# A change to a kernel

A Trainium2 kernel in raw Bass. Each change is traced through the code before it is run; then its result is given, and at the end why.

## The kernel

This version passes the check below. Parts that the changes do not touch are left out, as marked.

~~~python
import numpy as np
import concourse.bass as bass
from concourse import mybir
from contextlib import ExitStack
F32 = mybir.dt.float32
BF16 = mybir.dt.bfloat16
I32 = mybir.dt.int32
U8 = mybir.dt.uint8
ACT = mybir.ActivationFunctionType
ALU = mybir.AluOpType
AX = mybir.AxisListType
P = 128
# ... lines 13 to 28 left out
        self.before = 0
# ... lines 30 to 178 left out
def load_constants(m, ctx):
# ... lines 180 to 207 left out
    for s in m.signals:
        s.before += {m.loaded: 32, m.tables_loaded: 0}.get(s, 2)
# ... lines 210 to 215 left out
class Norm:
# ... lines 217 to 252 left out
    def close(self, steps):
        m, t = self.m, self.tiles
        for s, n in ((m.row_stats, t), (m.row_moments, t), (m.var_eps, 2), (m.row_rstd, 2), (m.normed, t)):
            s.before += n * steps
# ... lines 257 to 386 left out
def l0_block_ffn(m):
# ... lines 388 to 392 left out
    NB, TOP, HC = 16, 4, 4
    LOW, CHOSEN = -3.0e38, 3.0e38
    T, BT = B * S, 512
    STEPS, TS = T // BT, BT // P
    with ExitStack() as ctx:
# ... lines 398 to 412 left out
        SPREAD = CHOICE + 2
# ... lines 414 to 649 left out
def pair_attention(m, tag, wq, wk, wv, wo, bo, bq=None, bk=None, bv=None, mask=None, mask_t=None, key_bias=None, follow=None):
# ... lines 651 to 663 left out
    XT, Q, K, V, MX, OT, ONT, OUT = range(8)
    jobs = []
    for b in range(B):
        if b == 0:
            jobs += [(-100, XT, 0, 0), (-99, Q, 0, 0)]
        elif b == 1:
            jobs += [(-14, XT, 1, 0), (-12, Q, 1, 0)]
        else:
            jobs += [(16 * b - 35, K, b, 0), (16 * b - 34, XT, b, 0), (16 * b - 32, Q, b, 0)]
        jobs += [(16 * b - 1, V, b, 0), (16 * b - 5, MX, b, 0), (16 * b + 2, MX, b, 1), (16 * b + 20, OT, b, 0),
                 (16 * b + 22, OT, b, 1), (16 * b + 24, ONT, b, 0), (16 * b + 25, OUT, b, 0)]
    jobs.sort()
    number = {j[1:]: n for n, j in enumerate(jobs)}
    filled_at = {h: job for h, *job in jobs}
# ... lines 678 to 680 left out
    with ExitStack() as ctx:
# ... lines 682 to 737 left out
        with nc.Block() as block:
# ... lines 739 to 831 left out
            def _(pool):
# ... lines 833 to 849 left out
                def split_keys(b):
                    pool.wait_ge(*is_drained(K, b, 0))
# ... lines 852 to 857 left out
                def split_queries(b):
                    pool.wait_ge(*is_drained(Q, b, 0))
# ... lines 860 to 907 left out
            def _(dve):
# ... lines 909 to 916 left out
                def scale(b):
                    dve.wait_ge(*m.row_rstd.after(min(b, 2) + 1))
                    if b >= 2:
                        dve.wait_ge(*is_filled(XT, b - 2, 0))
# ... lines 921 to 944 left out
                def add_output(b):
                    dve.wait_ge(*is_filled(OUT, b, 0))
# ... lines 947 to 955 left out
                dve.wait_ge(*is_drained(Q, 0, 0))
# ... lines 957 to 962 left out
                for t in range(-LEAD, LAST_SLOT + 1):
                    for j in range(2):
# ... lines 965 to 967 left out
                        job, b, n = filled_at.get(2 * t + j - 1, (None, 0, 0))
                        if job == OT:
                            normalise(b, n)
                        if job == OUT:
# ... lines 972 to 974 left out
                        if follow is not None:
                            at, offset = divmod(2 * t + j - FOLLOWED, 16)
                            if offset == 0 and 0 <= at < B - 1:
                                dve.wait_ge(*is_drained(OUT, at, 0))
                            if 0 <= at < B - 1:
                                follow.vector(dve, at, offset)
                dve.wait_ge(*m.misc_drained.after(len(jobs)))
# ... lines 982 to 986 left out
            def _(act):
# ... lines 988 to 999 left out
                def drain(job, b, half):
                    act.wait_ge(*is_filled(job, b, half))
                    drained = m.misc_drained.sem
                    if job == XT:
                        act.activation(xnT[b % 2][:], misc[:, 0:S], ACT.Copy).then_inc(drained, 1)
                    if job == Q:
                        if b >= 1:
                            act.wait_ge(*m.q_split.after(b))
                        if bq is None:
                            act.activation(q_all[:], misc[:, 0:S], ACT.Copy, scale=SC).then_inc(drained, 1)
                        else:
                            act.wait_ge(*m.ready_made.after(1))
                            act.activation(q_all[:], misc[:, 0:S], ACT.Identity, bias=bq_s[:, 0:1], scale=SC).then_inc(drained, 1)
                    if job == K:
                        if b >= 2:
                            act.wait_ge(*(m.k_split.after(b - 2) if b > 2 else first.all_split))
                        if bk is None:
                            act.activation(k_all, misc[:], ACT.Copy).then_inc(drained, 1)
                        else:
                            act.activation(k_all, misc[:], ACT.Identity, bias=bk_s[:, 0:1]).then_inc(drained, 1)
                    if job == V:
                        if b >= NV:
                            act.wait_ge(*m.pv_done.after(4 * (b - NV + 1)))
                        else:
                            act.wait_ge(*m.zeroed.after(2 * NV))
                        act.activation(v[b % NV][:].rearrange("p c (h w) -> p (c h) w", w=32)[:, :, 0:HD],
                                       misc[:].rearrange("p (n e) -> p n e", e=HD), ACT.Copy).then_inc(drained, 1)
                    if job == MX:
                        n = 2 * b + half
                        if n >= 2:
                            act.wait_ge(*landed(m.max_moved, n - 2, 32))
                        act.activation(mT[n % 2][:], misc[0:24, 0:S], ACT.Copy).then_inc(drained, 1)
                    if job == ONT:
                        act.activation(onT[:], misc[:, 0:S], ACT.Copy).then_inc(drained, 1)
                drain(XT, 0, 0)
                drain(Q, 0, 0)
# ... lines 1036 to 1040 left out
                for t in range(-LEAD, LAST_SLOT + 1):
                    for j in range(2):
# ... lines 1043 to 1047 left out
                        job, b, half = filled_at.get(2 * t + j - 1, (None, 0, 0))
                        if job not in (None, OT, OUT):
                            drain(job, b, half)
            @block.tensor
            def _(pe):
                def fill(job, b, half):
# ... lines 1054 to 1056 left out
                    if (job, b) == (XT, 1):
                        pe.wait_ge(*m.bo_spread.after(1))
                    if job == XT:
# ... lines 1060 to 1062 left out
                    if job == Q:
                        if b == 0:
                            pe.wait_ge(*m.qk_loaded.after(NQK))
                        pe.wait_ge(*is_drained(XT, b, 0))
                        ins = pe.matmul(misc[:, 0:S], wq_s[:], xnT[b % 2][:], start=True, stop=True)
                    if job == K:
                        pe.wait_ge(*ctx_landed(b))
                        ins = pe.matmul(misc[:], wk_s[:], ctx_of(b), start=True, stop=True)
                    if job == V:
# ... lines 1072 to 1086 left out
                    if job == OUT:
# ... lines 1088 to 1125 left out
                def outputs(group, c):
                    b, g = divmod(group, 4)
                    pe.wait_ge(*m.exp_done.after(2 * (2 * group + 1) + c // 2 + 1))
                    if c == 0:
                        if group:
                            pe.wait_ge(*m.pv_copied.after(group))
                        if g == 0:
                            pe.wait_ge(*is_drained(V, b, 0))
# ... lines 1134 to 1138 left out
                fill(XT, 0, 0)
                fill(Q, 0, 0)
                pe.wait_ge(*m.loaded.after(NLOAD))
                pe.wait_ge(*is_drained(Q, 0, 0))
# ... lines 1143 to 1161 left out
        for s, n in ((m.loaded, NLOAD), (m.qk_loaded, NQK), (m.row_stats, NT), (m.row_moments, NT), (m.var_eps, 3), (m.row_rstd, 3),
# ... lines 1163 to 1168 left out
                     (m.misc_filled, len(jobs)), (m.misc_drained, len(jobs)),
# ... lines 1170 to 1313 left out
class FirstLocal:
    SHIFT, TURN, QK, V = 0, 1, 2, 2 + 2 * TPB
    JOBS = V + TPB
# ... lines 1317 to 1343 left out
    def fill(self, pe, n, out, empty):
# ... lines 1345 to 1353 left out
                ins = pe.transpose(out[:, t * P:(t + 1) * P], self.hb[:, t, :], k["ident"])
            return ins
        if n == self.QK:
            pe.wait_ge(*m.local_loaded.after(48))
            pe.wait_ge(*empty(self.TURN))
        j, w = divmod(n - self.QK, 2) if n < self.V else (n - self.V, 2)
        return pe.matmul(out[:], self.hT[:, j * P:(j + 1) * P], self.wqkv[:, w * 512:(w + 1) * 512], start=True, stop=True)
    def drain(self, act, n, bank):
        if n == self.SHIFT:
            return act.activation(self.hb[:, :, D // 2:D], bank[:, 0:2 * TPB * D // 2].rearrange("p (t e) -> p t e", e=D // 2), ACT.Copy)
        if n == self.TURN:
            return act.activation(self.hT[:], bank[:], ACT.Copy)
        if n < self.V:
            j, w = divmod(n - self.QK, 2)
            return act.activation(self.qk[:, j, w].rearrange("p h e -> p (h e)"), bank[:], ACT.Copy)
        return act.activation(self.v[:, n - self.V, :], bank[:], ACT.Copy)
    def square(self, act, j, empty):
        for w in range(2):
            act.wait_ge(*empty(self.QK + 2 * j + w))
        act.activation(self.sq[j], self.qk[:, j].rearrange("p w h e -> p (w h e)"), ACT.Square).then_inc(self.m.local_squared.sem, 1)
    def power(self, pool, j):
        m, cols = self.m, slice(j * 2 * self.NH, (j + 1) * 2 * self.NH)
        pool.wait_ge(*m.local_squares_ready.after(j + 1))
        pool.tensor_tensor(self.rn[:, cols], self.ssc[:, cols], m.consts["minus_half"][:, 0:2 * self.NH], ALU.pow).then_inc(m.local_powers.sem, 1)
    def tables(self, dve):
        m, k, HD = self.m, self.m.consts, self.HD
        dve.wait_ge(*m.local_loaded.after(48))
        for w, (a, bb) in enumerate((("rot_qa", "rot_qb"), ("rot_ka", "rot_kb"))):
            sc = lambda lo, n: self.scales[:, w, lo:lo + n].unsqueeze(1).to_broadcast([P, TPB, n])
            fa = k[a].rearrange("p (t e) -> p t e", e=HD)
            fb = k[bb].rearrange("p (t e) -> p t e", e=HD)
            dve.tensor_tensor(self.ta[:, w], fa, sc(0, HD), ALU.mult).then_inc(m.local_tables.sem, 1)
            dve.tensor_tensor(self.tb[:, w, :, 0:32], fb[:, :, 0:32], sc(32, 32), ALU.mult).then_inc(m.local_tables.sem, 1)
            dve.tensor_tensor(self.tb[:, w, :, 32:64], fb[:, :, 32:64], sc(0, 32), ALU.mult).then_inc(m.local_tables.sem, 1)
    def copy_half(self, dve):
        dve.tensor_copy(self.hb[:, :, 0:D // 2], self.y[:, 0:2 * TPB, 0:D // 2]).then_inc(self.m.local_unshifted.sem, 1)
    def sum_squares(self, dve, j):
        m, NH = self.m, self.NH
        dve.wait_ge(*m.local_squared.after(j + 1))
        dve.tensor_reduce(self.ss[:, j, :], self.sq[j].rearrange("p (h e) -> p h e", e=self.HD), AX.X, ALU.add).then_inc(m.local_summed.sem, 1)
        dve.wait_ge(*m.local_summed.after(j + 1))
        dve.tensor_scalar(self.ssc[:, j * 2 * NH:(j + 1) * 2 * NH], self.ss[:, j, :], 1e-24, None, ALU.max).then_inc(m.local_squares_ready.sem, 1)
    def rotate(self, dve, j, empty):
        m, NH, HD = self.m, self.NH, self.HD
        dve.wait_ge(*m.local_tables.after(6))
        dve.wait_ge(*empty(self.QK + 2 * j + 1))
        dve.tensor_tensor(self.own[:, j], self.qk[:, j], self.ta[:, :, j, :].unsqueeze(2).to_broadcast([P, 2, NH, HD]), ALU.mult)\
            .then_inc(m.local_rotated.sem, 1)
        for w in range(2):
            for hf in range(2):
                to, of = slice(32 * hf, 32 * hf + 32), slice(32 - 32 * hf, 64 - 32 * hf)
                dve.tensor_tensor(self.other[j][:, w, :, to], self.qk[:, j, w, :, of], self.tb[:, w, j, to].unsqueeze(1).to_broadcast([P, NH, 32]),
                                  ALU.mult).then_inc(m.local_rotated.sem, 1)
    def normalise(self, dve, j):
        m, NH = self.m, self.NH
        flat = lambda t: t.rearrange("p w h e -> p (w h e)")
        dve.wait_ge(*m.local_rotated.after(5 * (j + 1)))
        dve.tensor_tensor(flat(self.own[:, j]), flat(self.own[:, j]), flat(self.other[j]), ALU.add).then_inc(m.local_added.sem, 1)
        dve.wait_ge(*m.local_added.after(j + 1))
        dve.wait_ge(*m.local_powers.after(j + 1))
        heads = self.own[:, j].rearrange("p w h e -> p (w h) e")
        dve.tensor_tensor(heads, heads, self.rn[:, j * 2 * NH:(j + 1) * 2 * NH].unsqueeze(2).to_broadcast([P, 2 * NH, self.HD]),
                          ALU.mult).then_inc(m.local_normed.sem, 1)
    def close(self):
        m = self.m
        for s, n in ((m.local_loaded, 48), (m.local_tables, 6), (m.local_unshifted, 1), (m.local_squared, TPB), (m.local_summed, TPB),
                     (m.local_squares_ready, TPB), (m.local_rotated, 5 * TPB), (m.local_added, TPB), (m.local_powers, TPB), (m.local_normed, TPB)):
            s.before += n
def wide_attention(m):
    nc, d, x, k = m.nc, m.dram, m.x, m.consts
    first = m.first_pairs
    local = m.local = FirstLocal(m, first)
    y = local.y
    hd, NG = 64, HEADS // 2
    ROUNDS = 2
    NC = NG // ROUNDS
    QB, KB = S // BLK, KV // BLK
    STEPS = ROUNDS * QB
    UNITS = 2 * STEPS
    RING = 2
# ... lines 1434 to 1451 stand in the diff
        return jobs
    before = [(XT, 0, 0), (Q, 0, 0), (Q, 0, 1)]
    steps = {(b, s): step_jobs(b, s) for b in range(B) for s in range(STEPS)}
    behind = [(LOCAL, B - 1, 6), (LOCAL, B - 1, 7), (OUT, B - 1, 0), (OUT, B - 1, 1)]
    jobs = before + [job for b in range(B) for s in range(STEPS) for job in steps[b, s]] + behind
    number = {job: n for n, job in enumerate(jobs)}
    with ExitStack() as ctx:
        sb = lambda name, shape, dt=F32: sbuf(m, ctx, f"{name}_l2x", shape, dt)
        st, mv = sb("st", [P, NT, 6]), sb("mv", [P, NT, 2])
        ve, rs = sb("ve", [P, NT]), sb("rs", [P, NT])
        out_st, out_mv = sb("out_st", [P, NT, 6]), sb("out_mv", [P, NT, 2])
        out_ve, out_rs = sb("out_ve", [P, NT]), sb("out_rs", [P, NT])
        xn = [sb(f"xn{u}", [P, TPB, D]) for u in range(2)]
        xnT = [sb(f"xnT{u}", [P, S]) for u in range(2)]
        wq, wk = first.wq, first.wk
        wo = sb("wo", [P, NG, D])
        bo = sb("bo", [P, D])
        key_u8 = sb("key_u8", [P, B * KV], U8)
        ctxT = [first.ctxT, sb("ctxT1", [P, KV])]
        q, kT, v = sb("q", [P, NG, S]), first.kT, first.values
        mask_b = [sb(f"mask_b{u}", [P, KV], BF16) for u in range(2)]
        nmax = sb("nmax", [P, 2, UNITS])
        sums = sb("sums", [P, ROUNDS, 2, QB])
        inv = sb("inv", [P, 2 * QB])
        spread = [sb(f"spread{r}", [P, 2 * QB, BLK]) for r in range(ROUNDS)]
        probs = [sb(f"probs{n}", [P, KV]) for n in range(4)]
        pT = [sb(f"pT{r}", [P, 2, KB, S]) for r in range(ROUNDS)]
        o = sb("o", [P, NG, S])
        scratch = [sb("scratch", [P, 2 * 512])[:], wq[:]]
        local.works_in(scratch, scratch)
        ring = [psum(m, ctx, f"ring{n}_l2x", [P, 512]) for n in range(RING)]
        s_ps = [psum(m, ctx, f"s_ps{n}_l2x", [P, KV]) for n in range(2)]
        pv_ps = psum(m, ctx, "pv_ps_l2x", [P, NC, 512])
        bank = lambda job: ring[number[job] % RING]
        fills = lambda job: m.filled[number[job] % RING].sem
        drains = lambda job: m.drained[number[job] % RING].sem
        free = lambda job: m.drained[number[job] % RING].after(number[job] // RING)
        full = lambda job: m.filled[number[job] % RING].after(number[job] // RING + 1)
        empty = lambda job: m.drained[number[job] % RING].after(number[job] // RING + 1)
        empty_local = lambda n: empty((LOCAL, B - 1, n))
        last_two = lambda of: sorted((job for job in of if job in number), key=lambda job: number[job])[-RING:]
        half = lambda f, b, r, n: [(f, b, i) for i in range(n * r // ROUNDS, n * (r + 1) // ROUNDS)]
        of_scores = lambda b, r: last_two(half(K, b, r, NG) + half(Q, b, r, NQ))
        of_values = lambda b, r: last_two(half(V, b, r, NV))
        def ahead(b, s):
            return (b, s + 1) if s + 1 < STEPS else (b + 1, 0)
        with nc.Block() as block:
            @block.sync
            def _(sp):
                def load_ctx(b):
                    sp.dma_start(ctxT[b % 2][:], d["ctxT"][:, b * KV:(b + 1) * KV]).then_inc(m.streamed[b % 2].sem, 16)
                sp.dma_start(key_u8[:], d["key_mask"][0].partition_broadcast(P)).then_inc(m.mask_landed[0].sem, 16)
                load_ctx(1)
                sp.dma_start(bo[:], d["L2_xattn_b_out"][0].partition_broadcast(P)).then_inc(m.bias_loaded.sem, 16)
                sp.dma_start(wo[:], d["L2_xattn_Wout"].rearrange("(g p) n -> p g n", p=P)).then_inc(m.loaded.sem, 16)
                for b in range(2, B):
                    if b > 2:
                        sp.wait_ge(*full((V, b - 2, NV - 1)))
                    load_ctx(b)
                local.load(sp, 0)
            @block.gpsimd
            def _(pool):
                def power(t0, t1, n):
                    pool.wait_ge(*m.var_eps.after(n))
                    pool.tensor_tensor(rs[:, t0:t1], ve[:, t0:t1], k["minus_half"][:, 0:t1 - t0], ALU.pow).then_inc(m.row_rstd.sem, 1)
                def add_bias(b):
                    pool.wait_ge(*m.normed.after(TPB * (b + 1)))
                    rows = x[:, TPB * b:TPB * (b + 1), :]
                    pool.tensor_tensor(rows, rows, bo[:].unsqueeze(1).to_broadcast([P, TPB, D]), ALU.add).then_inc(m.bias_added.sem, 1)
                def spread_inv(n):
                    pool.wait_ge(*m.sums_inverted.after(n + 1))
                    if n >= ROUNDS:
                        pool.wait_ge(*m.pv_done.after(n - 1))
                    pool.tensor_tensor(spread[n % ROUNDS][:], inv[:].unsqueeze(2).to_broadcast([P, 2 * QB, BLK]),
                                       k["eye32"].unsqueeze(1).to_broadcast([P, 2 * QB, BLK]), ALU.mult).then_inc(m.inv_spread.sem, 1)
                def out_power(b):
                    cols = slice(TPB * b, TPB * (b + 1))
                    pool.wait_ge(*m.out_eps.after(b + 1))
                    pool.tensor_tensor(out_rs[:, cols], out_ve[:, cols], k["minus_half"][:, 0:TPB], ALU.pow).then_inc(m.out_rstd.sem, 1)
# ... lines 1531 to 1546 left out
            def _(dve):
# ... lines 1548 to 1555 left out
                def scale(b):
                    dve.wait_ge(*m.row_rstd.after(1 if b == 0 else 2))
                    if b >= 2:
                        dve.wait_ge(*full((XT, b - 2, 0)))
                    for t in range(TPB * b, TPB * (b + 1)):
                        dve.tensor_scalar(xn[b % 2][:, t % TPB, :], x[:, t, :], mv[:, t, 0:1], rs[:, t:t + 1], ALU.subtract, ALU.mult)\
                            .then_inc(m.normed.sem, 1)
                def convert_mask(b):
                    if b >= 2:
                        dve.wait_ge(*m.max_ready.after(UNITS * (b - 1)))
                    dve.tensor_scalar(mask_b[b % 2][:], key_u8[:, b * KV:(b + 1) * KV], 0.0, -1e30, ALU.is_equal, ALU.mult)\
                        .then_inc(m.mask_ready.sem, 1)
                def maxima(b, s):
                    if s == 0:
                        dve.wait_ge(*m.mask_ready.after(b + 1))
                    for w in range(2):
                        n = 2 * s + w
                        dve.wait_ge(*m.scores_ready.after(UNITS * b + n + 1))
                        if UNITS * b + n >= 4:
                            dve.wait_ge(*m.turned.after(UNITS * b + n - 3))
                        dve.tensor_tensor_reduce(out=probs[n % 4][:], in0=s_ps[w][:], in1=mask_b[b % 2][:], scale=-1.0, scalar=3e38,
                                                 op0=ALU.add, op1=ALU.min, accum_out=nmax[:, b % 2, n:n + 1]).then_inc(m.max_ready.sem, 1)
                def turn_probs(b, s):
                    r, qb = divmod(s, QB)
                    n = ROUNDS * b + r
                    if qb == 0 and n >= ROUNDS:
                        dve.wait_ge(*m.pv_done.after(n - 1))
                    for w in range(2):
                        unit = 2 * s + w
                        dve.wait_ge(*m.probs_ready.after(UNITS * b + unit + 1))
                        dve.transpose(pT[r][:, w, :, BLK * qb:BLK * (qb + 1)], probs[unit % 4][:].rearrange("p (k t) -> p k t", t=BLK))\
                            .then_inc(m.turned.sem, 1)
                def invert_sums(n):
                    dve.wait_ge(*m.probs_ready.after(2 * QB * (n + 1)))
                    if n >= 1:
                        dve.wait_ge(*m.inv_spread.after(n))
                    dve.reciprocal(inv[:], sums[:, n % ROUNDS].rearrange("p w q -> p (w q)")).then_inc(m.sums_inverted.sem, 1)
                def normalise_outputs(n):
                    rows = o[:, NC * (n % ROUNDS):NC * (n % ROUNDS + 1), :]
                    dve.wait_ge(*m.inv_copied.after(n + 1))
                    dve.tensor_tensor(rows, pv_ps[:, :, 0:S], rows, ALU.mult).then_inc(m.pv_copied.sem, 1)
                def drain(job):
                    f, b, j = job
                    if f == OUT:
                        dve.wait_ge(*m.bias_added.after(b + 1))
                        dve.wait_ge(*full(job))
                        rows = x[:, TPB * b + j, :]
                        dve.tensor_tensor(rows, bank(job)[:, 0:D], rows, ALU.add).then_inc(drains(job), 1)
                def out_moments(b):
                    for j in range(TPB):
                        dve.wait_ge(*empty((OUT, b, j)))
                    for t in range(TPB * b, TPB * (b + 1)):
                        dve.bn_stats(out_st[:, t, :], x[:, t, :]).then_inc(m.out_stats.sem, 1)
                    dve.wait_ge(*m.out_stats.after(TPB * (b + 1)))
                    for t in range(TPB * b, TPB * (b + 1)):
                        dve.bn_aggr(out_mv[:, t, :], out_st[:, t, :]).then_inc(m.out_moments.sem, 1)
                    dve.wait_ge(*m.out_moments.after(TPB * (b + 1)))
                    cols = slice(TPB * b, TPB * (b + 1))
                    dve.tensor_scalar(out_ve[:, cols], out_mv[:, cols, 1], LN_EPS, None, ALU.add).then_inc(m.out_eps.sem, 1)
                def out_scale(b):
                    dve.wait_ge(*m.out_rstd.after(b + 1))
                    for t in range(TPB * b, TPB * (b + 1)):
                        dve.tensor_scalar(y[:, t, :], x[:, t, :], out_mv[:, t, 0:1], out_rs[:, t:t + 1], ALU.subtract, ALU.mult)\
                            .then_inc(m.out_normed.sem, 1)
                moments(0, TPB)
                scale(0)
                moments(TPB, NT)
                dve.memset(local.y_padded[:, 0:TPB, :], 0.0).then_inc(m.zeroed.sem, 1)
                dve.wait_ge(*m.mask_landed[0].after(16))
                convert_mask(0)
                maxima(0, 0)
                scale(1)
                for b in range(B):
                    for s in range(STEPS):
                        n = ROUNDS * b + s // QB
                        if ahead(b, s)[0] < B:
                            maxima(*ahead(b, s))
                        turn_probs(b, s)
                        if s % QB == 0 and n >= 2:
                            normalise_outputs(n - 2)
                        if s % QB == 0 and n >= 1:
# ... lines 1637 to 1643 stand in the diff
                        if s == 6 and b + 1 < B:
                            convert_mask(b + 1)
                        if s == 10 and b + 2 < B:
                            scale(b + 2)
                        if b + 1 == B and s == 9:
                            dve.wait_ge(*m.out_normed.after(2 * TPB))
                            local.copy_half(dve)
                            local.tables(dve)
                        if b + 1 == B and s == 14:
                            local.sum_squares(dve, 0)
                normalise_outputs(LAST - 1)
                invert_sums(LAST)
                dve.wait_ge(*m.scores_ready.after(UNITS * B))
                local.rotate(dve, 0, empty_local)
                local.sum_squares(dve, 1)
                local.rotate(dve, 1, empty_local)
                local.normalise(dve, 0)
                normalise_outputs(LAST)
                local.normalise(dve, 1)
                for job in behind:
                    drain(job)
                out_moments(B - 1)
                out_scale(B - 1)
            @block.scalar
            def _(act):
                def drain(job):
                    f, b, n = job
                    if f == OUT:
                        return
                    act.wait_ge(*full(job))
                    if f == XT:
                        ins = act.activation(xnT[b % 2][:], bank(job)[:, 0:S], ACT.Copy)
                    if f == Q:
                        ins = act.activation(q[:, 2 * n:2 * n + 2, :].rearrange("p g s -> p (g s)"), bank(job)[:], ACT.Copy, scale=hd ** -0.5)
                    if f == K:
                        ins = act.activation(kT[:, n, :], bank(job)[:], ACT.Copy)
                    if f == V:
                        ins = act.activation(first.place_values(n), bank(job)[:], ACT.Copy)
                    if f == LOCAL:
                        ins = local.drain(act, n, bank(job))
                    ins.then_inc(drains(job), 1)
                    if f == LOCAL and n in (local.QK + 1, local.QK + 3):
                        local.square(act, (n - local.QK) // 2, empty_local)
                def exponentials(b, s):
                    r, qb = divmod(s, QB)
                    if qb == 0 and ROUNDS * b + r >= ROUNDS:
                        act.wait_ge(*m.sums_inverted.after(ROUNDS * b + r - 1))
                    for w in range(2):
                        n = 2 * s + w
                        act.wait_ge(*m.max_ready.after(UNITS * b + n + 1))
                        act.activation(probs[n % 4][:], probs[n % 4][:], ACT.Exp, bias=nmax[:, b % 2, n:n + 1], scale=-1.0,
                                       accum_out=sums[:, r, w, qb:qb + 1]).then_inc(m.probs_ready.sem, 1)
                def copy_inv(n):
                    b, r = divmod(n, ROUNDS)
                    act.wait_ge(*m.pv_done.after(n + 1))
                    if b >= 1:
                        for j in range(TPB):
                            act.wait_ge(*full((OUT, b - 1, j)))
                    act.activation(o[:, NC * r:NC * (r + 1), :], pv_ps[:, :, S:2 * S], ACT.Copy).then_inc(m.inv_copied.sem, 1)
                for job in before:
                    drain(job)
                exponentials(0, 0)
                for b in range(B):
                    for s in range(STEPS):
# ... lines 1708 to 1717 stand in the diff
                copy_inv(LAST)
            @block.tensor
            def _(pe):
                def fill(job):
                    f, b, n = job
                    if f == XT:
                        pe.wait_ge(*m.normed.after(TPB * (b + 1)))
                    if f == Q and n == 0:
                        pe.wait_ge(*empty((XT, b, 0)))
                    if f == K and n == 0:
                        pe.wait_ge(*m.streamed[b % 2].after(16 * ((b - 1) // 2 + 1)))
                    if f == V:
                        r = n // (NV // ROUNDS)
                        if n % (NV // ROUNDS) == 0:
                            pe.wait_ge(*m.pv_done.after(ROUNDS * (b - 1) + r + 1))
                    if f == OUT and n == 0:
                        if b == 0:
                            pe.wait_ge(*m.loaded.after(16))
                        pe.wait_ge(*m.pv_copied.after(ROUNDS * (b + 1)))
                    if f == LOCAL and n == local.SHIFT:
                        pe.wait_ge(*m.out_normed.after(2 * TPB))
                    if number[job] >= RING:
                        pe.wait_ge(*free(job))
                    out = bank(job)
                    if f == LOCAL:
                        ins = local.fill(pe, n, out, empty_local)
                    if f == XT:
                        for j in range(TPB):
                            ins = pe.transpose(out[:, j * P:(j + 1) * P], xn[b % 2][:, j, :], k["ident"])
                    if f == Q:
                        for e in range(2):
                            g = 2 * n + e
                            ins = pe.matmul(out[:, e * S:(e + 1) * S], wq[:, g * P:(g + 1) * P], xnT[b % 2][:], start=True, stop=True)
                    if f == K:
                        ins = pe.matmul(out[:], wk[:, n * P:(n + 1) * P], ctxT[b % 2][:], start=True, stop=True)
                    if f == V:
                        ins = first.project_values(pe, n, out, ctxT[b % 2])
                    if f == OUT:
                        for g in range(NG):
                            ins = pe.matmul(out[:, 0:D], o[:, g, n * P:(n + 1) * P], wo[:, g, :], start=(g == 0), stop=(g == NG - 1))
                    ins.then_inc(fills(job), 1)
                def scores(b, s):
                    r, qb = divmod(s, QB)
                    if qb == 0:
                        for of in of_scores(b, r):
                            pe.wait_ge(*empty(of))
                    if (b, s) > (0, 0):
                        pe.wait_ge(*m.max_ready.after(UNITS * b + 2 * s))
                    for w in range(2):
                        rows = slice(hd * w, hd * (w + 1))
                        for c in range(NC):
                            g = NC * r + c
                            ins = pe.matmul(s_ps[w][BLK * c:BLK * (c + 1), :], q[rows, g, BLK * qb:BLK * (qb + 1)], kT[rows, g, :],
                                            start=True, stop=True)
                        ins.then_inc(m.scores_ready.sem, 1)
                def outputs(n, blocks):
                    b, r = divmod(n, ROUNDS)
                    for kb in blocks:
                        if kb == 0:
                            pe.wait_ge(*m.turned.after(2 * QB * (n + 1)))
                            if n:
                                pe.wait_ge(*m.pv_copied.after(n))
                            for of in of_values(b, r):
                                pe.wait_ge(*empty(of))
                        for c in range(NC):
                            for w in range(2):
                                pe.matmul(pv_ps[hd * w:hd * (w + 1), c, 0:S], v[BLK * c:BLK * (c + 1), r, kb, hd * w:hd * (w + 1)],
                                          pT[r][BLK * c:BLK * (c + 1), w, kb, :], start=(kb == 0), stop=(kb == KB - 1))
                    if blocks[-1] == KB - 1:
                        pe.wait_ge(*m.inv_spread.after(n + 1))
                        for c in range(NC):
                            for w in range(2):
                                ins = pe.matmul(pv_ps[hd * w:hd * (w + 1), c, S:2 * S], k["ones"][BLK * c:BLK * (c + 1), 0:hd],
                                                spread[r][BLK * c:BLK * (c + 1), QB * w:QB * (w + 1), :].rearrange("p q t -> p (q t)"),
                                                start=True, stop=True)
                        ins.then_inc(m.pv_done.sem, 1)
                for job in before:
                    fill(job)
                scores(0, 0)
                for b in range(B):
                    for s in range(STEPS):
# ... lines 1799 to 1801 left out
                        for job in steps[b, s]:
                            fill(job)
                        if n >= 1 and s % QB in blocks_of:
                            outputs(n - 1, blocks_of[s % QB])
# ... lines 1806 to 1808 left out
        for n in range(RING):
            for s in (m.filled[n], m.drained[n]):
                s.before += len(range(n, len(jobs), RING))
# ... lines 1812 to 1938 left out
def l1_bit_ffn(m):
# ... lines 1940 to 1942 left out
    STEPS = 4
# ... lines 1944 to 1947 left out
    with ExitStack() as ctx:
# ... lines 1949 to 1965 left out
        jobs = []
        for i in range(STEPS):
            jobs += [("hidden", TS * i + j) for j in range(TS)]
            lo = (VALUES if i < 2 else KEYS)[0] + TS * (i % 2)
            jobs += [("pairs", n) for n in range(lo, lo + TS)]
        number = {job: n for n, job in enumerate(jobs)}
        with nc.Block() as block:
# ... lines 1973 to 2059 left out
            def _(act):
# ... lines 2061 to 2083 left out
                def copy_pairs(i):
# ... lines 2085 to 2087 left out
                    for n in range(lo, lo + TS):
                        act.wait_ge(*m.filled[n % TS].after(n // TS + 1))
                        act.activation(pairs.place(jobs[n][1]), ring[n % TS][:], ACT.Copy).then_inc(m.drained[n % TS].sem, 1)
# ... lines 2091 to 2112 left out
            def _(pe):
# ... lines 2114 to 2129 left out
                def project_pairs(i):
# ... lines 2131 to 2133 left out
                    for n in range(lo, lo + TS):
                        free(n)
                        pairs.product(pe, jobs[n][1], ring[n % TS][:]).then_inc(m.filled[n % TS].sem, 1)
# ... lines 2137 to 2186 left out
        for s in m.filled[0:TS] + m.drained[0:TS]:
            s.before += len(jobs) // TS
# ... lines 2189 to 2204 left out
def local_attention(m, layer):
# ... lines 2206 to 2208 left out
    NG = NH // 2
# ... lines 2210 to 2212 left out
    QK = 0
    TURN = QK + 2 * TPB
    V = TURN + 2 * TPB
    LAST = V + TPB
    SUMS = LAST + 1
    SPREAD = SUMS + 1
    OUT = SPREAD + NG // 2
    GROUP = OUT + 1
    PER = GROUP + NG - 1
    STEPS = NH // 2
    due = [[QK, QK + 1, QK + 2, LAST],
           [TURN, TURN + 1, TURN + 2, TURN + 3, SUMS, GROUP],
           [SPREAD, SPREAD + 1, QK + 3, V, GROUP + 1],
           [V + 1, OUT, GROUP + 2]]
# ... lines 2227 to 2230 left out
    AHEAD_OF_LOOP = [(0, f) for f in range(TURN, V)] + [(1, f) for f in range(QK, TURN)]
    CHAIN = 3 * TPB
    with ExitStack() as ctx:
# ... lines 2234 to 2272 left out
        with nc.Block() as block:
# ... lines 2274 to 2320 left out
            def _(dve):
# ... lines 2322 to 2345 left out
                def drain(i, u, f, at):
                    if SPREAD <= f < OUT:
                        if f == SPREAD:
                            dve.wait_ge(*(ring.empty(*turn(i, u, LAST)) if i is not PAIRS else ring.empty(PAIRS, 0, 0)))
                        dve.wait_ge(*ring.full(*at))
                        g = 2 * (f - SPREAD)
                        og = o[1 - u][:, g:g + 2, :].rearrange("p g t -> p (g t)")
                        dve.tensor_tensor(og, ring.bank(*at[1:])[:], og, ALU.mult).then_inc(ring.drains(*at[1:]), 1)
                    if f == OUT:
                        dve.wait_ge(*ring.full(*at))
                        rows = m.y_padded[:, bass.ds(TPB * (2 * i + u), TPB), :]
                        dve.tensor_tensor(rows, ring.bank(*at[1:])[:, 0:TPB * D].rearrange("p (t d) -> p t d", d=D), rows, ALU.add)\
                            .then_inc(ring.drains(*at[1:]), 1)
# ... lines 2359 to 2377 left out
                def attend(i, u, left=2):
                    b = 2 * i + u
                    at = lambda f: turn(i, u, f)
                    for s in range(STEPS):
# ... lines 2382 to 2393 left out
                        if s == 2:
                            for f in range(SPREAD, OUT):
                                drain(i, u, f, turn(i, u, f))
                            if left >= 2:
                                normalise(b + 2, 0)
                        if s == 3:
# ... lines 2400 to 2402 left out
                            drain(i, u, OUT, turn(i, u, OUT))
# ... lines 2404 to 2409 left out
                for n, f in enumerate(range(LAST, GROUP)):
                    drain(PAIRS, 0, f, (PAIRS, 0, n))
            @block.scalar
            def _(act):
# ... lines 2414 to 2417 left out
                def drain(i, u, f, at, unused=False):
                    if unused:
                        act.wait_ge(*ring.full(*at))
                        act.sem_inc(ring.drains(*at[1:]), 1)
                        return
                    if QK <= f < TURN:
                        j, w = divmod(f - QK, 2)
                        act.wait_ge(*ring.full(*at))
                        act.activation(qk[:, j, w].rearrange("p h e -> p (h e)"), ring.bank(*at[1:])[:], ACT.Copy)\
                            .then_inc(ring.drains(*at[1:]), 1)
                    if TURN <= f < V and (f - TURN) % 2 == 0:
                        cols = slice((f - TURN) // 2 * P, ((f - TURN) // 2 + 1) * P)
                        act.wait_ge(*ring.full(*at))
                        act.activation(q[1 - u][:, :, cols], ring.bank(*at[1:])[:].rearrange("p (g t) -> p g t", t=P), ACT.Copy)\
                            .then_inc(ring.drains(*at[1:]), 1)
                    if TURN <= f < V and (f - TURN) % 2:
                        j = (f - TURN) // 2
                        act.wait_ge(*ring.full(*at))
                        act.activation(kT[1 - u][:, :, j * P:(j + 1) * P], ring.bank(*at[1:])[:].rearrange("p (g t) -> p g t", t=P), ACT.Copy)\
                            .then_inc(ring.drains(*at[1:]), 1)
                    if V <= f < LAST:
                        act.wait_ge(*ring.full(*at))
                        act.activation(v[1 - u][:, f - V, :], ring.bank(*at[1:])[:], ACT.Copy).then_inc(ring.drains(*at[1:]), 1)
                    if f == SUMS:
                        act.wait_ge(*ring.full(*at))
                        act.activation(invT[0:3 * HEADS, :], ring.bank(*at[1:])[0:3 * HEADS, 0:S], ACT.Copy).then_inc(ring.drains(*at[1:]), 1)
                    if f == LAST or f >= GROUP:
                        act.wait_ge(*ring.full(*at))
                        to = o[1 - u][:, NG - 1, :] if f == LAST else o[u][:, f - GROUP, :]
                        act.activation(to, ring.bank(*at[1:])[:, 0:S], ACT.Copy).then_inc(ring.drains(*at[1:]), 1)
                for b, f in AHEAD_OF_LOOP:
                    drain(-1, 1, f, prepared(b, f))
# ... lines 2450 to 2472 left out
                def attend(i, u, left=2):
                    b = 2 * i + u
                    for s in range(STEPS):
# ... lines 2476 to 2479 left out
                        for f in sooner:
                            drain(i, u, f, turn(i, u, f), unused=f < (LAST, TURN, 0)[left])
                        if s + 1 < STEPS or left >= 1:
                            exponentials(*ahead(i, u, s + 1))
                        for f in due[s][len(sooner):]:
                            if f in (QK, QK + 2) and left >= 2:
                                act.wait_ge(*m.rotated.after(4 * TPB * (b + 1) + 4 * (f // 2 + 1)))
                            drain(i, u, f, turn(i, u, f), unused=f < (LAST, TURN, 0)[left])
                            if f in (QK + 1, QK + 3) and left >= 2:
                                square(b + 2, (f - QK) // 2, lambda f: turn(i, u, f))
                            if f == V + 1 and left >= 1:
# ... lines 2491 to 2496 left out
                for n, f in enumerate(range(LAST, GROUP)):
                    drain(PAIRS, 0, f, (PAIRS, 0, n))
            @block.tensor
            def _(pe):
                def fill(i, u, f, at, prepares=None, unused=False):
# ... lines 2502 to 2514 left out
                    elif f < V:
# ... lines 2516 to 2522 left out
                    elif f < LAST:
                        j = f - V
# ... lines 2525 to 2533 left out
                    elif SPREAD <= f < OUT:
# ... lines 2535 to 2540 left out
                    elif f == OUT:
                        pe.wait_ge(*ring.free(*at))
                        pe.wait_ge(*(ring.empty(*turn(i, u, OUT - 1)) if i is not PAIRS else ring.empty(PAIRS, 0, OUT - 1 - LAST)))
# ... lines 2544 to 2570 left out
                for f in range(TURN, V):
# ... lines 2572 to 2592 left out
                def attend(i, u, left=2):
                    b = 2 * i + u
                    for s in range(STEPS):
                        if s + 1 == STEPS and left >= 1:
                            for f in range(TURN, V):
# ... lines 2598 to 2609 left out
                    for f in range(V, LAST):
# ... lines 2611 to 2625 left out
def gelu_ffn(m, layer, total=None):
# ... lines 2627 to 2635 left out
    NB, TB = T // BT, BT // P
    RING = 4
    half = D // 2
    with ExitStack() as ctx:
# ... lines 2640 to 2655 left out
        SHIFT, HIDDEN, LOCAL = range(3)
        behind = {(2, 0): [0], (2, 1): [1], (2, 2): [2, 3], (3, 0): [4, 5], (3, 1): [6], (3, 2): [7]} if local else {}
        jobs = [(SHIFT, i) for i in range(NB)]
        for i in range(NB):
            for c in range(NC):
                jobs += [(HIDDEN, i, c, 0), (HIDDEN, i, c, 1)] + [(LOCAL, n) for n in behind.get((i, c), ())]
        index = {job: n for n, job in enumerate(jobs)}
# ... lines 2663 to 2672 left out
        with nc.Block() as block:
# ... lines 2674 to 2769 left out
            def _(act):
# ... lines 2771 to 2786 left out
                def drain_local(i, c):
                    for n in behind.get((i, c), ()):
                        at = index[LOCAL, n]
                        act.wait_ge(*full(at))
                        local.drain(act, n, bank(at)).then_inc(drains(at), 1)
# ... lines 2792 to 2805 left out
            def _(pe):
# ... lines 2807 to 2841 left out
                def fill_local(i, c):
                    for n in behind.get((i, c), ()):
# ... lines 2844 to 2866 left out
        for n in range(RING):
            for s in (m.filled[n], m.drained[n]):
                s.before += len(range(n, len(jobs), RING))
# ... lines 2870 to 2881 left out
def l3_quantised_ffn(m):
# ... lines 2883 to 2886 left out
    NB, TB = T // BT, BT // P
# ... lines 2888 to 3170 left out
~~~

## The check

Each version is built for the chip and then run in the instruction-level simulator with its race detector on. The run must end, and the outputs must be finite and agree with the reference within bounds. A version can fail by a data race, a semaphore race, a deadlock, NaN or inf, wrong values, a read of memory that it has not written, or a refusal by the build. The simulator fills memory that was never written with NaN and refuses most reads of bytes that still belong to an earlier tile.

## Change 1, to the kernel above

~~~diff
--- before.py
+++ after.py
@@ -1434,18 +1434,20 @@
     LAST = ROUNDS * B - 1
     XT, Q, K, V, OUT, LOCAL = range(6)
     NQ, NV = NG // 2, 2 * CPB
-    this_batch = {0: [(K, 4), (K, 5), (K, 6)], 1: [(K, 7)], 2: [(Q, 2)], 3: [(Q, 3)], 4: [(V, 0)], 5: [(V, 1)], 6: [(V, 2)], 7: [(V, 3)],
-                  14: [(V, 4), (V, 5)], 15: [(V, 6), (V, 7)]}
-    next_batch = {7: [(XT, 0)], 8: [(K, 0), (K, 1), (K, 2)], 9: [(K, 3)], 11: [(Q, 0)], 13: [(Q, 1)]}
-    last_batch = {10: [(OUT, 0)], 12: [(OUT, 1)]}
-    end_values = {8: [(V, 4), (V, 5)], 9: [(V, 6), (V, 7)]}
+    this_batch = {1: [(K, 4), (K, 5)], 2: [(K, 6), (K, 7)], 4: [(Q, 2), (Q, 3)], 6: [(V, 0), (V, 1)], 8: [(V, 2), (V, 3)],
+                  14: [(V, 4)], 15: [(V, 5)]}
+    after_batch = {0: [(V, 6), (V, 7)]}
+    next_batch = {6: [(XT, 0)], 9: [(K, 0), (K, 1)], 10: [(K, 2), (K, 3)], 12: [(Q, 0), (Q, 1)]}
+    last_batch = {13: [(OUT, 0)], 14: [(OUT, 1)]}
+    end_values = {8: [(V, 2), (V, 3)], 9: [(V, 4), (V, 5)], 10: [(V, 6), (V, 7)]}
     for_local = {10: [0], 11: [1], 12: [2], 13: [3], 14: [4], 15: [5]}
-    blocks_of = {1: range(0, 3), 2: range(3, 6), 3: range(6, 8), 4: range(8, 10), 5: range(10, 12), 6: range(12, 14), 7: range(14, 16)}
+    blocks_of = {3: range(0, 5), 5: range(5, 10), 7: range(10, 16)}
     def step_jobs(b, s):
         end = b + 1 == B
         jobs = [(f, b - 1, n) for f, n in last_batch.get(s, ()) if b > 0]
         own = end_values if end and s >= QB else this_batch
         jobs += [(f, b, n) for f, n in own.get(s, ()) if b > 0 or f == Q]
+        jobs = [(f, b - 1, n) for f, n in after_batch.get(s, ()) if b > 1] + jobs
         jobs += [(f, b + 1, n) for f, n in next_batch.get(s, ()) if not end]
         if end:
             jobs += [(LOCAL, b, n) for n in for_local.get(s, ())]
@@ -1637,7 +1639,7 @@
                             invert_sums(n - 1)
                         for job in steps[b, s]:
                             drain(job)
-                        if s == 13 and b > 0:
+                        if s == 14 and b > 0:
                             out_moments(b - 1)
                         if s == 15 and b > 0:
                             out_scale(b - 1)
@@ -1708,10 +1710,10 @@
                         n = ROUNDS * b + s // QB
                         if ahead(b, s)[0] < B:
                             exponentials(*ahead(b, s))
+                        for job in steps[b, s]:
+                            drain(job)
                         if s % QB == 0 and n >= 2:
                             copy_inv(n - 2)
-                        for job in steps[b, s]:
-                            drain(job)
                 copy_inv(LAST - 1)
                 for job in behind[0:TPB]:
                     drain(job)
~~~

### Trace

1. Hunks.
- Hunk 1 rewrites the step tables. K, Q and V fills move in pairs, except `(V, 4)` and `(V, 5)` at steps 14 and 15, `(V, 6), (V, 7)` go to step 0 of the following batch through `after_batch`, OUT moves to steps 13 and 14, XT to step 6, and `blocks_of` splits the PV product 5/5/6 at steps 3, 5 and 7. It touches `number`, the ring banks, `filled`/`drained`, `kT`, `q`, `v`, `ctxT`, `pv_ps` and `o`.
- Hunk 2 moves `out_moments(b - 1)` on VectorE from step 13 to step 14.
- Hunk 3 makes ScalarE drain the step's jobs before `copy_inv(n - 2)`.

2. Sizes. `[P, 512]` ring banks with `e * S:(e + 1) * S` for two e give S = 256, so QB = 8 with 32-row blocks. STEPS = 16 and UNITS = 32. `blocks_of` ends at 16, so KB = 16. K runs 0..7, so NG = 8, NC = 4, NQ = 4 and NV = 8. TPB = 2. B is not printed; the batch traces use B = 4.

3. Is every job still listed once?
- A middle batch b has XT, K0-3, Q0-1 from batch b-1 (steps 6, 9, 10, 12). It has K4-7, Q2-3 and V0-5 from `this_batch`, and V6-7 from step 0 of batch b+1.
- The guard `if b > 1` keeps out (V,0,·), which batch 0 never had, and admits (V,1,6) in batch 2.
- The last batch takes V0-1 at step 6, then `end_values` at 8, 9, 10 for V2-7. Its step 0 still emits the previous batch's V6-7.
- No duplicate appears, and the closing `len(range(n, len(jobs), RING))` follows the list.

4. Do the `last_two` waits still cover both ring slots? Scores of round 0 end in Q0, Q1, adjacent at step 12. Round 1 ends in Q2, Q3, adjacent at step 4. Values of round 0 end in V2, V3 at step 8. Round 1 ends in V6, V7, adjacent at step 0, or at step 10 in the last batch. Consecutive numbers hit both slots of RING = 2, and a slot's count includes all earlier jobs there, because each refill waits `free(job)`. This closes.

5. `kT` and `q` overwrites.
- K(b+1,0) at step 9 overwrites round 0 heads. Their last reader is scores(b,7), issued in advance at step 6 or 7. The drain waits `full(job)`, and the Trainium skill's TensorE page states matmuls complete in program order, so the scores are finished.
- K(b,4..7) at steps 1-2 and Q2-3 at step 4 replace round 1 data last read by scores(b-1,15).
- Needs ahead: scores(b,8) is issued by step 8 and waits for Q2-3 from step 4. scores(b+1,0), issued around step 15, needs Q1 from step 12.
- The exact place of `scores(*ahead)` in the PE loop is left out; either end of the step keeps these orders.

6. `v` overwrites.
- V0 at step 6 waits `m.pv_done.after(ROUNDS * (b - 1) + r + 1)` = 2b-1, which is outputs(2b-2), finished on PE at step 15 of batch b-1.
- V4 at step 14 waits 2b, which is outputs(2b-1), finished at step 7 of batch b. The last batch's V4 at step 9 also comes after it.
- V6-7 carry no wait of their own and follow V4 on PE.
- Readers: outputs(2b) starts at step 11 after V2-3 at step 8; outputs(2b+1) starts at step 3 of batch b+1 after V6-7 at step 0. Both wait `empty(of)`. No PE wait refers to a later PE instruction.

7. Does late V7 endanger `ctxT`? `load_ctx(b)` for b = 3 waits `full((V, 1, 7))`, now filled at batch 2 step 0. K(3,0) wants that context at batch 2 step 9 through `streamed[1]` ≥ 32. V7 is the last reader of its buffer. The DMA therefore sits between them, with no cycle.

8. Does ScalarE draining before `copy_inv` close a loop?
- Batch 2 step 0, n = 4: ScalarE issues exponentials(2,1), then drains V(1,6) and V(1,7), then does copy_inv(2).
- PE reaches V6 after at most scores(2,1), which needs maxima(2,0), done by VectorE at the previous step 15. V6 and V7 need V4 and V5 drained, which ScalarE did earlier.
- VectorE at step 0 does maxima(2,1) and turn_probs(2,0) before `normalise_outputs(2)`, so the scores and exponentials do not hang on copy_inv.
- The turn waits pv_done for outputs(2), sent at the previous step 7 of the round.

9. The same at step 8: jobs V2, V3. Preceding jobs are V0, V1, XT at step 6, so V2 waits for V1 and V3 for XT, both drained by ScalarE at step 6. copy_inv(n-2) follows. PE then needs pv_copied only at step 11. No cycle.

10. XT one step earlier: it needs scale(b+1), run at step 10 of batch b-1, or before the loop for b = 0. Its drain writes `xnT[(b+1) % 2]`, last read by Q(b-1,3) at step 4 of batch b-1. Ordered by PE completion and `full`.

11. OUT later, and `o`.
- OUT(b-1) at steps 13-14 waits pv_copied ≥ 2b; normalise_outputs(2b-1) ran at step 8.
- copy_inv(2b), which overwrites `o`, runs at step 0 of batch b+1 and waits `full((OUT, b - 1, j))` for both j. The read is fenced.
- Ring: OUT0, OUT1, V4, V5. V4 waits for VectorE's OUT0 drain at step 13, V5 for the step 14 drain. VectorE before those needs only scores and exponentials already ahead, plus bias_added. No loop forms.

12. Hunk 2. `out_moments(b - 1)` waits `empty((OUT, b, j))` for both outputs, the second now drained at step 14 just before it. At step 13 it would have blocked its own queue. `out_scale` at 15 waits out_rstd. Pool's loop is left out, but the VectorE order of invert_sums (8), out_moments, sum_squares(0) and the next invert_sums (0) is unchanged, and pv_done still arrives at step 7 of each round.

13. Split accumulation in `pv_ps`. Blocks 0-4, 5-9 and 10-15 cover all 16 kb once. Scores and ring jobs between them use other banks, and start is only at kb == 0. The sums matmuls use columns S:2S with start=True after the last kb, so the cleared bits, not data, harm nothing; the skill's PSUM page says only bits are cleared. The first block waits `m.pv_copied.after(n)`, and the row groups lie in separate banks c. This closes.

14. Local jobs in the last batch. LOCAL2, OUT0, LOCAL3 now share a parity for 2 and 3. `square` waits both empties by `number`, and `rotate` comes after sum_squares(0), which waits that square. The scratch over `wq` is first written after LOCAL5 at step 15, while Q(B-1,3) read it at step 4. SHIFT at step 10 needs out_normed for batches 0 and 1, done by step 15 of batch 2.

15. Weighing: no wait turns backward, no buffer loses its fence, and no operand form is new. The riskiest access is V6-7 written a batch late; `pe.wait_ge(*empty(of))` in `outputs` and `full((V, b - 2, NV - 1))` on the loader close it. The forecast is a pass, with the left-out Pool and PE loop lines as the remaining doubt.

Verdict before the run: it passes the check (chance of passing: 90 in 100).

### Result

The version passed the check. It also gave the right result on a Trainium2 chip.

## Why change 1 passed

A near version deadlocked:

~~~text
DeadlockException: Deadlock detected!
simulate(): machine quiescent with 20 timeline(s) still parked — deadlock:
  core 0 I-6673: parked on SemWait { wait: SyncWait { sync_type: semaphore, id: 110, ant_name: Some("bank0_filled"), wait_mode: sem_ge_imm, wait_value: Some(40), wait_reg: None }, receive_overhead_ns: 0 }
  core 0 I-6699: parked on SemWait { wait: SyncWait { sync_type: semaphore, id: 134, ant_name: Some("sums_inverted"), wait_mode: sem_ge_imm, wait_value: Some(28), wait_reg: None }, receive_overhead_ns: 35 }
[cut]
~~~

From that version to this one:

~~~diff
--- before.py
+++ after.py
@@ -1438,6 +1438,6 @@
                   14: [(V, 4)], 15: [(V, 5)]}
     after_batch = {0: [(V, 6), (V, 7)]}
-    next_batch = {6: [(XT, 0)], 9: [(K, 0), (K, 1)], 10: [(K, 2)], 12: [(K, 3)], 14: [(Q, 0)], 15: [(Q, 1)]}
-    last_batch = {10: [(OUT, 0)], 12: [(OUT, 1)]}
+    next_batch = {6: [(XT, 0)], 9: [(K, 0), (K, 1)], 10: [(K, 2), (K, 3)], 12: [(Q, 0), (Q, 1)]}
+    last_batch = {13: [(OUT, 0)], 14: [(OUT, 1)]}
     end_values = {8: [(V, 2), (V, 3)], 9: [(V, 4), (V, 5)], 10: [(V, 6), (V, 7)]}
     for_local = {10: [0], 11: [1], 12: [2], 13: [3], 14: [4], 15: [5]}
@@ -1640,5 +1640,5 @@
                         for job in steps[b, s]:
                             drain(job)
-                        if s == 13 and b > 0:
+                        if s == 14 and b > 0:
                             out_moments(b - 1)
                         if s == 15 and b > 0:
~~~

The risky place is the last query job of the next batch. `exponentials(*ahead(b, s))` at step 15 is exponentials(b+1, 0). It waits on `m.max_ready`, which needs maxima, which needs `m.scores_ready`. The scores wait on `empty(of)` for Q0 and Q1, from `last_two`. ScalarE alone drains those, and within a step its `drain(job)` comes after `exponentials`. Q1 must therefore sit before step 15. The line `12: [(Q, 0), (Q, 1)]` does that, so both drains are issued three steps earlier.

The near version had `15: [(Q, 1)]`. With b = 0, ScalarE waits for exponentials(1, 0) before it can drain Q(1, 1), and scores(1, 0) wait for that drain. The cycle follows from the printed ScalarE order, wherever PE issues its scores.

The two named waits are likely bystanders: `full((V, b - 2, NV - 1))` on the loader for `bank0_filled`, and `spread_inv` on Pool for `sums_inverted`. The list is cut and does not name the pair. The rule comes from the code: a queue may not wait on work that needs its own later instruction. The OUT and `out_moments` moves also differ; they were not run alone, and this cycle does not need them.

The trace in hindsight. The forecast was right. Step 5 decided it: "scores(b+1,0), issued around step 15, needs Q1 from step 12", which is the margin the near version lacked. Step 8 traced ScalarE's exponentials before its drains, but only at step 0; the same order was not spelled out for Q1 at step 15. Step 2's B = 4 is a guess, step 5's place of the scores call and step 12's Pool order rest on left-out lines, and so does step 14's scratch use, since `works_in` is not printed. The simulator run settles those doubts for this version there; the chip result was also right.

To carry over. When jobs move between steps of a software pipeline, check that every job needed by work issued one step ahead is drained in a strictly earlier step, on any engine that does its ahead work before its drains.
